# A change to a kernel

A Trainium2 kernel in raw Bass. Each change is traced through the code before it is run; then its result is given, and at the end why.

## The inputs

From the reference program:

~~~python
kernel_name = 'mk_conv_preact_d2_conv_nchw128_1a9ae1'
~~~

The reference program's inputs, by name, type and shape:

~~~text
x: float32 [16, 128, 64, 64]
L0_conv_g_pos: float32 [3, 128, 128, 3, 3]
L0_conv_g_neg: float32 [3, 128, 128, 3, 3]
L0_conv_bias: float32 [128]
L0_conv_input_factor: float32 []
L0_conv_output_factor: float32 []
L1_conv_Wq: float32 [64, 128]
L1_conv_Wk: float32 [64, 128]
L1_conv_Wv: float32 [64, 128]
L1_conv_B: float32 [64, 64]
L1_conv_Wm: float32 [128, 64]
~~~

## The kernel

This version passes the check below. Parts that the changes do not touch are left out, as marked.

~~~python
from contextlib import ExitStack
import concourse.bass as bass
from concourse import mybir
ALU = mybir.AluOpType
ACT = mybir.ActivationFunctionType
F32 = mybir.dt.float32
F16 = mybir.dt.float16
P = 128
B, H, W = 16, 64, 64
NP = 3
IC = 64
GROUP = 4
EPS = 1e-5
ROWS = 16
NG = H // ROWS
PX = ROWS * W
HALF = PX // 2
TP = ROWS // 2
PW = W + 2
STEPS = NG * NP
LAYER2 = 4
LEVELS = 127.0
C = 0.6 / LEVELS
ALPHA = 0.1 * C * C
KAPPA = 1023.0 / (LEVELS + ALPHA * LEVELS ** 3)
WSCALE = 64.0
STEP = 2.0 ** -8
ADC = C * 0.01 / STEP / (KAPPA * WSCALE)
CLIP = 16.0 / STEP
ROUND = 1.5 * 2.0 ** 23
ADC_SCALE = (2 * ADC, ADC, ADC)
ADC_ROUND = (2 * ROUND, ROUND, -ROUND)
ADC_CLIP = (2 * CLIP, CLIP, CLIP)
def conv_layers_kernel(nc, x, g_pos, g_neg, bias, in_factor, out_factor, Wq, Wk, Wv, Bm, Wm, out):
# ... lines 35 to 39 left out
    with ctx:
        def sb(name, shape, dt=F32):
            return ctx.enter_context(nc.sbuf_tensor(name, shape, dt))
        def sem(name):
            return ctx.enter_context(nc.semaphore(name))
        xs = [sb(f"xs{i}", [P, H * W]) for i in range(2)]
        x1 = sb("x1", [P, 2, H * W])
        fh = sb("fh", [P, H + 2, PW], F16)
        fl = sb("fl", [P, H + 2, PW], F16)
        T = [sb(f"T{i}", [P, 2, 4, H // 2, PW], F16) for i in range(2)]
        TH = [t[:, 0] for t in T]
        TL = [t[:, 1] for t in T]
# ... lines 52 to 64 stand in the diff
        mv = two("mv", [P, 2])
        gin = two("gin", [P, GROUP + 1])
        gst = two("gst", [P, 6])
        gmv = two("gmv", [P, 2])
        gv = two("gv", [P, 1])
# ... lines 70 to 81 stand in the diff
        mhalf = sb("mhalf", [P, 1])
        bcol = sb("bcol", [P, 1])
        inf = sb("inf", [P, 1])
        outf = sb("outf", [P, 1])
        fin = sb("fin", [P, 1])
        CK = P * 9
        gp = x1[:, 0, 0:NP * CK]
        gn = x1[:, 1, 0:NP * CK]
        ws = T[1][:, :, :, :, :].rearrange("p a b c d -> p (a b c d)")[:, 0:2 * 9 * 2 * P].bitcast(F32)
        ws = ws.rearrange("p (i y j c) -> p i y j c", i=NP, y=3, j=2)
        wqk_in, wv_in, bm_in, wm_in = (u[0][:, :, :].rearrange("p r w -> p (r w)")[:, n * P:(n + 1) * P]
                                       for n in range(4))
# ... lines 94 to 99 stand in the diff
        small_loaded = sem("small_loaded")
        pads_zero = sem("pads_zero")
        consts_made = sem("consts_made")
        const_step = sem("const_step")
        w_step = sem("w_step")
        w_turned = sem("w_turned")
        w_high = sem("w_high")
        w_done = sem("w_done")
# ... lines 108 to 113 stand in the diff
        mid_mixed = sem("mid_mixed")
        conv_ready = sem("conv_ready")
        rounded = sem("rounded")
        clipped = sem("clipped")
        summed = sem("summed")
        combined = sem("combined")
# ... lines 120 to 124 left out
        squared = sem("squared")
        cubed = sem("cubed")
        f_ready = sem("f_ready")
# ... lines 128 to 132 left out
        aggregated = [sem("aggregated0"), sem("aggregated1")]
        spread = [sem("spread0"), sem("spread1")]
        grouped = [sem("grouped0"), sem("grouped1")]
        gstats = [sem("gstats0"), sem("gstats1")]
        gmean = [sem("gmean0"), sem("gmean1")]
        gvar = [sem("gvar0"), sem("gvar1")]
# ... lines 139 to 147 stand in the diff
        nd_ready = sem("nd_ready")
        rec_ready = sem("rec_ready")
# ... lines 150 to 155 stand in the diff
            values = [v if isinstance(v, int) else eng.to_reg(v) for _, v in waits]
            eng.wait_ge(consts_made, 1)
            for (s, _), v in zip(waits, values):
                eng.wait_ge(s, v)
        def winograd_rows(eng, f, t, g):
            d = [f[:, g * ROWS + k:g * ROWS + k + ROWS - 1:2, :] for k in range(4)]
            rows = slice(g * TP, (g + 1) * TP)
            eng.tensor_tensor(t[:, 0, rows, :], d[0], d[2], ALU.subtract)
            eng.tensor_tensor(t[:, 1, rows, :], d[1], d[2], ALU.add)
            eng.tensor_tensor(t[:, 2, rows, :], d[2], d[1], ALU.subtract)
            return eng.tensor_tensor(t[:, 3, rows, :], d[3], d[1], ALU.subtract)
        block = ctx.enter_context(nc.Block())
        def nth(image, per_image, m, back=0):
            return image * per_image + (m + 1 - back * per_image)
        def phases(eng, phase):
# ... lines 171 to 173 left out
            with eng.Fori(2, B - 3, 2) as p:
                phase(p, 0, True, True, True)
                phase(p + 1, 1, True, True, True)
            phase(B - 2, 0, True, True, True)
            phase(B - 1, 1, True, True, False)
            phase(B, 0, True, False, False)
        @block.sync
        def _(sp):
            def load(image, parity, g):
                cols = slice(g * PX, (g + 1) * PX)
                sp.dma_start(xs[parity][:, cols].rearrange("p (a n) -> p a n", a=1),
                             x_v[:, bass.ds(image, 1), cols]).then_inc(loaded[g], 16)
            def store(image, parity, k):
                sp.wait_ge(second_done, nth(image, NG, k))
                cols = slice(k * PX, (k + 1) * PX)
                sp.dma_start(out_v[:, bass.ds(image, 1), cols],
                             x1[:, parity, cols].rearrange("p (a n) -> p a n", a=1)
# ... lines 191 to 194 left out
            sp.dma_start(bcol[:, :], bias.rearrange("(c a) -> c a", a=1)).then_inc(small_loaded, 16)
            sp.dma_start(inf[:, :], in_factor.partition_broadcast(P)).then_inc(small_loaded, 16)
            sp.dma_start(outf[:, :], out_factor.partition_broadcast(P)).then_inc(small_loaded, 16)
            for i in range(NP):
                sp.dma_start(gp[:, i * CK:(i + 1) * CK], gp_v[:, i, :]).then_inc(g_loaded[i], 16)
                sp.dma_start(gn[:, i * CK:(i + 1) * CK], gn_v[:, i, :]).then_inc(g_loaded[i], 16)
            sp.dma_start(wqk_in[0:IC, :], Wq).then_inc(small_loaded, 16)
            sp.dma_start(wqk_in[IC:P, :], Wk).then_inc(small_loaded, 16)
            sp.dma_start(wv_in[0:IC, :], Wv).then_inc(small_loaded, 16)
            sp.wait_ge(zeroed, 1)
            sp.dma_start(bm_in[0:IC, 0:IC], Bm).then_inc(small_loaded, 16)
            sp.dma_start(bm_in[IC:P, IC:P], Bm).then_inc(small_loaded, 16)
            sp.dma_start(wm_in[:, 0:IC], Wm).then_inc(small_loaded, 16)
            sp.dma_start(wm_in[:, IC:P], Wm).then_inc(small_loaded, 16)
            for g in range(NG - 1):
                load(1, 1, g)
            def phase(p, parity, prev, cur, nxt):
                if not cur and not prev:
                    return
                if nxt:
                    if prev:
                        sp.wait_ge(first_done, nth(p - 1, NG, NG - 1))
                    load(p + 1, 1 - parity, NG - 1)
                for g in range(NG):
                    if nxt and g < NG - 1 and not (isinstance(p, int) and p + 2 >= B):
                        sp.wait_ge(first_done, nth(p, NG, g))
                        load(p + 2, parity, g)
                    if prev:
                        store(p - 1, 1 - parity, g)
            phases(sp, phase)
            for k in range(NG):
                sp.wait_ge(stored[k], 16 * B)
        @block.tensor
        def _(pe):
            pe.wait_ge(consts_made, 1)
            for i in range(NP):
                for y in range(3):
                    n = i * 3 + y
                    pe.wait_ge(w_step, 5 * (i + 1))
                    bank = pairs[n // 2 % 3][:, n % 2, :]
# ... lines 235 to 237 left out
                    for j, src in enumerate((d[:, y, 0], ws[:, i, y, 0], ws[:, i, y, 1], d[:, y, 2])):
                        last = nc.tensor.transpose(bank[:, j * P:(j + 1) * P], src, ident[:, :])
                    last.then_inc(w_turned, 1)
            pe.wait_ge(small_loaded, 16 * 10)
            nc.tensor.transpose(L[0][:, 0:P], wqk_in, ident[:, :])
            nc.tensor.transpose(L[0][:, P:P + IC], wv_in[0:IC, :], ident[0:IC, 0:IC])
            nc.tensor.transpose(L[1][:, 0:P], bm_in, ident[:, :])
            nc.tensor.transpose(L[1][:, P:2 * P], wm_in, ident[:, :]).then_inc(small_turned, 1)
            def taps(out, plane, parity, g, j, fresh):
                rows = slice(g * TP, (g + 1) * TP)
                for y in range(3):
                    wh, wl = WH[:, plane, y, j, :], WL[:, plane, y, j, :]
                    th, tl = TH[parity][:, j, rows, y:y + W], TL[parity][:, j, rows, y:y + W]
                    nc.tensor.matmul(out, wh, th, start=fresh and y == 0, stop=False,
                                     skip_group_check=True)
                    nc.tensor.matmul(out, wh, tl, start=False, stop=False, skip_group_check=True)
                    last = nc.tensor.matmul(out, wl, th, start=False, stop=y == 2,
                                            skip_group_check=True)
                return last
            def middle(p, parity, n, first_image):
                g, i = divmod(n, NP)
# ... lines 259 to 261 left out
                if not first_image or n >= 3:
                    pe.wait_ge(rounded, nth(p, STEPS, n - 3))
                taps(pairs[n % 3][:, 0, :], i, parity, g, 1, True)
                taps(pairs[n % 3][:, 1, :], i, parity, g, 2, True).then_inc(mid_ready, 1)
            def outer(p, parity, n):
                g, i = divmod(n, NP)
                pe.wait_ge(mid_mixed, nth(p, STEPS, n))
                taps(pairs[n % 3][:, 0, :], i, parity, g, 0, False)
                taps(pairs[n % 3][:, 1, :], i, parity, g, 3, False).then_inc(conv_ready, 1)
            def group_stats(which, image):
# ... lines 272 to 333 stand in the diff
            for n in range(9):
                act.wait_ge(w_turned, n + 1)
                i, y = divmod(n, 3)
# ... lines 337 to 342 stand in the diff
                nc.scalar.activation(eb2[d, d], L[1][d, d], ACT.Exp).then_inc(b_exp, 1)
            def level(image, parity, q):
                if q == 0:
                    act.wait_ge(scale_ready, nth(image, 1, 0))
                b = q % 2
                if not (isinstance(image, int) and image == 0 and q < 2):
                    act.wait_ge(fl_ready, nth(image, NG, q - 2))
                    act.wait_ge(fh_ready, nth(image, NG, q - 2))
                nc.scalar.activation(lv[b][:, :], xs[parity][:, q * PX:(q + 1) * PX], ACT.Identity,
                                     bias=bi1[:, :], scale=sc1[:, :]).then_inc(leveled, 1)
# ... lines 353 to 367 stand in the diff
                if not first_image or n >= NP:
                    act.wait_ge(first_done, nth(p, NG, n // NP - 1))
                nc.scalar.activation(u[i][:, :, :].rearrange("p (t e) w -> p e t w", e=2),
                                     pairs[n % 3][:, :, :].rearrange("p e (t w) -> p e t w", w=W),
                                     ACT.Identity, bias=ADC_ROUND[i],
                                     scale=ADC_SCALE[i]).then_inc(rounded, 1)
# ... lines 374 to 391 stand in the diff
                        adc_round(p - 1, STEPS - 1, False)
                    elif n > 0 and cur:
# ... lines 394 to 405 stand in the diff
                dve.wait_ge(g_loaded[i], 32)
                gi = gp[:, i * CK:(i + 1) * CK]
                d = gi.rearrange("p (c y x) -> p y x c", y=3, x=3)
                nc.vector.tensor_tensor(gi, gi, gn[:, i * CK:(i + 1) * CK], ALU.subtract).then_inc(w_step, 1)
                dve.wait_ge(w_step, 5 * i + 1)
                nc.vector.tensor_tensor(esum, d[:, :, 0, :], d[:, :, 2, :], ALU.add).then_inc(w_step, 1)
                dve.wait_ge(w_step, 5 * i + 2)
                nc.vector.tensor_scalar(esum, esum, 0.5, None, ALU.mult).then_inc(w_step, 1)
                dve.wait_ge(w_step, 5 * i + 3)
                for j in range(2):
                    nc.vector.scalar_tensor_tensor(out=ws[:, i, :, j, :], in0=d[:, :, 1, :], scalar=0.5 - j, in1=esum,
                                                   op0=ALU.mult, op1=ALU.add).then_inc(w_step, 1)
                dve.wait_ge(w_step, 5 * i + 5)
            for n in range(3 * NP):
                i, y = divmod(n, 3)
                dve.wait_ge(w_high, n + 1)
                nc.vector.scalar_tensor_tensor(out=WL[:, i, y, :, :].rearrange("p j o -> p (j o)"),
# ... lines 423 to 433 stand in the diff
                    c = 2 * g + h
                    last = nc.vector.bn_stats(st[:, c, :], src[:, c * HALF:(c + 1) * HALF])
                last.then_inc(stats_in[which], 1)
                if g == NG - 1:
                    waits_apart(dve, (stats_in[which], nth(image, NG, NG - 1)))
                    nc.vector.bn_aggr(mv[which][:, :], st[:, :, :].rearrange("p a b -> p (a b)")
                                      ).then_inc(aggregated[which], 1)
            def group_moments(which, image):
                dve.wait_ge(grouped[which], nth(image, 1, 0))
                nc.vector.bn_stats(gst[which][:, :], L[which][:, 0:GROUP]).then_inc(gstats[which], 1)
                waits_apart(dve, (gstats[which], nth(image, 1, 0)))
                nc.vector.bn_aggr(gmv[which][:, :], gst[which][:, :]).then_inc(gmean[which], 1)
                dve.wait_ge(gmean[which], nth(image, 1, 0))
                nc.vector.tensor_scalar(gv[which][:, :], L[which][:, GROUP:GROUP + 1], 1.0 / GROUP, gmv[which][:, 1:2],
                                        ALU.mult, ALU.add).then_inc(gvar[which], 1)
            def stats_x(image, parity, g):
                dve.wait_ge(loaded[g], nth(image, 16, 15))
                channel_stats(0, xs[parity], image, g)
            def quantise(image, q):
                b = q % 2
                dve.wait_ge(leveled, nth(image, NG, q))
# ... lines 455 to 466 stand in the diff
                    dve.wait_ge(fl_ready, nth(image, NG, NG - 1, 1))
                rows = slice(1 + q * ROWS, 1 + (q + 1) * ROWS)
                nc.vector.tensor_scalar(fh[:, rows, 1:1 + W], lv[b][:, :].rearrange("p (r w) -> p r w", w=W),
                                        ROUND, ROUND, ALU.add, ALU.subtract).then_inc(fh_ready, 1)
            def rows_high(image, parity, g):
                dve.wait_ge(fh_ready, nth(image, NG, min(g + 1, NG - 1)))
                if not (isinstance(image, int) and image < 2):
# ... lines 474 to 480 stand in the diff
            def clip(p, n):
                i = n % NP
                dve.wait_ge(rounded, nth(p, STEPS, n))
                nc.vector.tensor_scalar(u[i][:, :, :], u[i][:, :, :], ADC_ROUND[i] - ADC_CLIP[i],
                                        ADC_ROUND[i] + ADC_CLIP[i], ALU.max, ALU.min).then_inc(clipped, 1)
            def finish_group(p, parity, g):
                uu = [t[:, :, :].rearrange("p r w -> p (r w)") for t in u]
                cols = slice(g * PX, (g + 1) * PX)
                dve.wait_ge(clipped, nth(p, STEPS, NP * g + 2))
                nc.vector.tensor_tensor(uu[1], uu[1], uu[2], ALU.add).then_inc(summed, 1)
                dve.wait_ge(summed, nth(p, NG, g))
                nc.vector.scalar_tensor_tensor(out=uu[1], in0=uu[0], scalar=ADC_ROUND[0], in1=uu[1],
                                               op0=ALU.subtract, op1=ALU.add).then_inc(combined, 1)
                dve.wait_ge(combined, nth(p, NG, g))
                dve.wait_ge(biased, nth(p, NG, g))
                if g == 0 and not (isinstance(p, int) and p < 2):
                    for k in range(NG):
                        dve.wait_ge(stored[k], nth(p, 16, 15, 2))
# ... lines 499 to 565 stand in the diff
            c = const_step
            nc.gpsimd.memset(ident[:, :], 0.0).then_inc(c, 1)
            nc.gpsimd.memset(gsum[:, :], 0.0).then_inc(c, 1)
            nc.gpsimd.memset(mask[:, :], 0.0).then_inc(c, 1)
            nc.gpsimd.memset(mhalf[:, :], -0.5).then_inc(c, 1)
# ... lines 571 to 576 left out
            for j in range(GROUP):
                for k in range(GROUP):
                    nc.gpsimd.tensor_tensor(gs[:, :, j], gs[:, :, j], iv[:, :, k], ALU.add).then_inc(c, 1)
                    pool.wait_ge(c, 6 + GROUP * j + k)
            for k in range(P // GROUP):
                nc.gpsimd.tensor_tensor(mask[:, :], mask[:, :], iv[:, k, :], ALU.add).then_inc(c, 1)
                pool.wait_ge(c, 22 + k)
            pool.wait_ge(small_loaded, 16 * 10)
            nc.gpsimd.tensor_scalar(inf[:, :], inf[:, :], LEVELS, None, ALU.mult).then_inc(consts_made, 1)
            pool.wait_ge(consts_made, 1)
            def spread_stats(which, image):
                waits_apart(pool, (aggregated[which], nth(image, 1, 0)))
                nc.gpsimd.tensor_scalar(gin[which][:, 0:GROUP], mask[:, :], mv[which][:, 0:1], None, ALU.mult)
                nc.gpsimd.tensor_copy(gin[which][:, GROUP:GROUP + 1], mv[which][:, 1:2]).then_inc(spread[which], 1)
            def inverse_std(which, image):
                s = pool_step[which]
                waits_apart(pool, (gvar[which], nth(image, 1, 0)))
                nc.gpsimd.tensor_scalar(rs[which][:, :], gv[which][:, :], EPS, None, ALU.add).then_inc(s, 1)
                pool.wait_ge(s, nth(image, 2, 0))
                nc.gpsimd.tensor_tensor(rs[which][:, :], rs[which][:, :], mhalf[:, :], ALU.pow).then_inc(s, 1)
            def scale_x(image):
                inverse_std(0, image)
                pool.wait_ge(pool_step[0], nth(image, 2, 1))
                if not (isinstance(image, int) and image == 0):
                    pool.wait_ge(leveled, nth(image, NG, NG - 1, 1))
                nc.gpsimd.tensor_tensor(sc1[:, :], rs[0][:, :], inf[:, :], ALU.mult).then_inc(scale_made, 1)
# ... lines 603 to 613 stand in the diff
                if q == 0 and not (isinstance(image, int) and image == 0):
                    pool.wait_ge(tl_ready, nth(image, NG, NG - 1, 1))
                nc.gpsimd.tensor_tensor(fl[:, rows, 1:1 + W], lv[q % 2][:, :].rearrange("p (r w) -> p r w", w=W),
                                        fh[:, rows, 1:1 + W], ALU.subtract).then_inc(fl_ready, 1)
            def rows_low(image, parity, g):
                pool.wait_ge(fl_ready, nth(image, NG, min(g + 1, NG - 1)))
                if not (isinstance(image, int) and image < 2):
# ... lines 621 to 645 stand in the diff
_INS = ["x", "L0_conv_g_pos", "L0_conv_g_neg", "L0_conv_bias", "L0_conv_input_factor", "L0_conv_output_factor",
        "L1_conv_Wq", "L1_conv_Wk", "L1_conv_Wv", "L1_conv_B", "L1_conv_Wm"]
_OUT = ((B, P, H, W), "float32")
def kernel(**inputs):
    import numpy as _np
# ... lines 651 to 655 left out
    for name in _INS:
        a = _np.atleast_1d(_np.ascontiguousarray(inputs[name]))
        arrays[f"in_{name}_dram"] = a
        args.append(nc.dram_tensor(f"in_{name}_dram", a.shape, _mybir.dt.from_np(a.dtype), kind="ExternalInput").ap())
    shape, dtype = _OUT
    args.append(nc.dram_tensor("out_0_dram", shape, _mybir.dt.from_np(_np.dtype(dtype)), kind="ExternalOutput").ap())
# ... lines 662 to 664 left out
~~~

## The check

Each version is built for the chip and then run in the instruction-level simulator with its race detector on. The run must end, and the outputs must be finite and agree with the reference within bounds. A version can fail by a data race, a semaphore race, a deadlock, NaN or inf, wrong values, a read of memory that it has not written, or a refusal by the build. The simulator fills memory that was never written with NaN and refuses most reads of bytes that still belong to an earlier tile.

## Change 1, to the kernel above

~~~diff
--- before.py
+++ after.py
@@ -52,13 +52,30 @@
         WH = sb("WH", [P, NP, 3, 4, P], F16)
         WL = sb("WL", [P, NP, 3, 4, P], F16)
         lv = [sb(f"lv{i}", [P, PX]) for i in range(2)]
-        nn = [sb(f"nn{i}", [P, PX], F16) for i in range(2)]
-        m2 = [sb(f"m2{i}", [P, HALF]) for i in range(2)]
+        nn = sb("nn", [P, PX], F16)
+        m2 = sb("m2", [P, HALF])
         u = [sb(f"u{i}", [P, ROWS, W]) for i in range(NP)]
-        ek = sb("ek", [P, HALF])
-        ekv = sb("ekv", [P, HALF])
-        rec = sb("rec", [P, HALF])
-        o2 = sb("o2", [P, HALF])
+        zf = sb("zf", [P, HALF])
+        last_t = T[0][:, :, :, :, :].rearrange("p a b c d -> p (a b c d)")
+        last_f = fh[:, :, :].rearrange("p r w -> p (r w)")
+        def work(name, dt, size):
+            own = sb(name, [P, size], dt)
+            half_words = size * (2 if dt == F32 else 1)
+            out = [own[:, :]]
+            for k in range(1, NG):
+                src, at = (last_f, free_f) if name in ("sa", "sb") else (last_t, free_t)
+                piece = src[:, at[0]:at[0] + half_words]
+                out.append(piece.bitcast(F32) if dt == F32 else piece)
+                at[0] += half_words
+            return out
+        free_t, free_f = [0], [0]
+        zh = work("zh", F16, PX)
+        zl = work("zl", F16, PX)
+        ek = work("ek", F32, HALF)
+        ekv = work("ekv", F32, HALF)
+        rec = work("rec", F32, HALF)
+        sa = work("sa", F16, HALF)
+        sbb = work("sb", F16, HALF)
         def two(name, shape):
             return [sb(f"{name}{i}", shape) for i in range(2)]
         st12 = two("st", [P, 2 * NG, 6])
@@ -70,12 +87,11 @@
         rs = two("rs", [P, 1])
         sc1 = sb("sc1", [P, 1])
         bi1 = sb("bi1", [P, 1])
-        ngm2 = sb("ngm2", [P, 1])
-        b3 = sb("b3", [P, 3])
-        wqkv = sb("wqkv", [P, 3 * IC])
-        wn = sb("wn", [P, 3 * IC])
+        bi2 = sb("bi2", [P, 1])
+        wqkv = [sb(f"wqkv{i}", [P, 3 * IC], F16) for i in range(2)]
         eb2 = sb("eb2", [P, P])
-        wmT = sb("wmT", [P, P])
+        wmh = sb("wmh", [P, P], F16)
+        wml = [sb(f"wml{i}", [P, P], F16) for i in range(2)]
         ident = sb("ident", [P, P])
         gsum = sb("gsum", [P, P])
         mask = sb("mask", [P, GROUP])
@@ -94,6 +110,7 @@
         esum = lv[0][:, 0:3 * P].rearrange("p (y c) -> p y c", y=3)
         pairs = [ctx.enter_context(nc.psum_tensor(f"pair{i}", [P, 2, HALF], F32)) for i in range(3)]
         L = [ctx.enter_context(nc.psum_tensor(f"L{i}", [P, HALF], F32)) for i in range(2)]
+        banks = [[t[:, :] for t in L]] + [[t[:, 0, :], t[:, 1, :]] for t in pairs]
         loaded = [sem(f"loaded{g}") for g in range(NG)]
         stored = [sem(f"stored{g}") for g in range(NG)]
         g_loaded = [sem(f"g_loaded{i}") for i in range(NP)]
@@ -108,6 +125,7 @@
         zeroed = sem("zeroed")
         b_exp = sem("b_exp")
         small_turned = sem("small_turned")
+        small_high = sem("small_high")
         small_done = sem("small_done")
         mid_ready = sem("mid_ready")
         m2_copied = sem("m2_copied")
@@ -139,9 +157,10 @@
         pool_step = [sem("pool_step0"), sem("pool_step1")]
         scale_made = sem("scale_made")
         scale_ready = sem("scale_ready")
-        wn_ready = sem("wn_ready")
-        bias_ready = sem("bias_ready")
-        bias_copied = sem("bias_copied")
+        z_scale = sem("z_scale")
+        zf_ready = sem("zf_ready")
+        zl_ready = sem("zl_ready")
+        zh_ready = sem("zh_ready")
         kv_ready = sem("kv_ready")
         exp_ready = sem("exp_ready")
         ekv_ready = sem("ekv_ready")
@@ -150,6 +169,8 @@
         ratio_ready = sem("ratio_ready")
         q_ready = sem("q_ready")
         o_ready = sem("o_ready")
+        o_high = sem("o_high")
+        o_low = sem("o_low")
         mix_ready = sem("mix_ready")
         second_done = sem("second_done")
         def waits_apart(eng, *waits):
@@ -272,62 +293,66 @@
                 pe.wait_ge(spread[which], nth(image, 1, 0))
                 nc.tensor.matmul(L[which][:, 0:GROUP + 1], gsum[:, :], gin[which][:, :],
                                  start=True, stop=True).then_inc(grouped[which], 1)
-            def both(bank, lhsT, rhs):
-                for h in range(2):
-                    last = nc.tensor.matmul(bank[h * IC:(h + 1) * IC, :], lhsT, rhs[h],
-                                            start=True, stop=True, skip_group_check=True)
+            def project(bank, cols, w):
+                high, low = (t[:, cols * IC:(cols + 1) * IC] for t in wqkv)
+                for m, (lhsT, rhs) in enumerate(((high, zh[w]), (low, zh[w]), (high, zl[w]))):
+                    for h in range(2):
+                        last = nc.tensor.matmul(bank[h * IC:(h + 1) * IC, :], lhsT,
+                                                rhs[:, h * HALF:(h + 1) * HALF], start=m == 0,
+                                                stop=m == 2, skip_group_check=True)
                 return last
-            def bias_products(image):
-                pe.wait_ge(wn_ready, nth(image, 1, 0))
-                for j in range(3):
-                    last = both(L[1][:, j:j + 1], wn[:, j * IC:(j + 1) * IC], [ngm2[:, :]] * 2)
-                last.then_inc(bias_ready, 1)
-            def halves(image_parity, k):
-                return [x1[:, image_parity, (2 * k + h) * HALF:(2 * k + h + 1) * HALF] for h in range(2)]
-            def keys_values(image, parity, k, nxt):
-                if k == 0:
-                    pe.wait_ge(bias_copied, nth(image, 1, 0))
-                    if nxt:
-                        pe.wait_ge(gvar[0], nth(image, 1, 0, -2))
-                else:
+            def keys_values(image, k, w, nxt):
+                pe.wait_ge(zh_ready, nth(image, NG, k))
+                pe.wait_ge(zl_ready, nth(image, 2 * NG, 2 * k + 1))
+                if k and not w:
                     pe.wait_ge(second_done, nth(image, NG, k - 1))
-                both(L[0], wn[:, IC:2 * IC], halves(parity, k))
-                both(L[1], wn[:, 2 * IC:3 * IC], halves(parity, k)).then_inc(kv_ready, 1)
-            def numerator_denominator(image, k):
+                if k == 0 and nxt:
+                    pe.wait_ge(gvar[0], nth(image, 1, 0, -2))
+                if w:
+                    pe.wait_ge(rounded, STEPS * B)
+                project(banks[w][0], 1, w)
+                project(banks[w][1], 2, w).then_inc(kv_ready, 1)
+            def numerator_denominator(image, k, w):
                 pe.wait_ge(exp_ready, nth(image, NG, k))
-                nc.tensor.matmul(L[0][:, :], eb2[:, :], ek[:, :], start=True, stop=True)
+                nc.tensor.matmul(banks[w][0], eb2[:, :], ek[w], start=True, stop=True)
                 pe.wait_ge(ekv_ready, nth(image, NG, k))
-                nc.tensor.matmul(L[1][:, :], eb2[:, :], ekv[:, :], start=True, stop=True).then_inc(nd_ready, 1)
-            def queries(image, parity, k):
+                nc.tensor.matmul(banks[w][1], eb2[:, :], ekv[w], start=True, stop=True).then_inc(nd_ready, 1)
+            def queries(image, k, w):
                 pe.wait_ge(rec_ready, nth(image, NG, k))
-                both(L[0], wn[:, 0:IC], halves(parity, k)).then_inc(q_ready, 1)
-            def mix(image, k):
-                pe.wait_ge(o_ready, nth(image, NG, k))
-                nc.tensor.matmul(L[1][:, :], wmT[0:IC, :], o2[0:IC, :], start=True, stop=True)
-                nc.tensor.matmul(L[0][:, :], wmT[IC:P, :], o2[IC:P, :], start=True, stop=True).then_inc(mix_ready, 1)
+                project(banks[w][0], 0, w).then_inc(q_ready, 1)
+            def mix(image, k, w):
+                pe.wait_ge(o_low, nth(image, NG, k))
+                for h, src in ((0, sa[w]), (1, sbb[w])):
+                    out = banks[w][1 - h]
+                    nc.tensor.matmul(out, wmh[:, :], src, start=True, stop=False)
+                    last = nc.tensor.matmul(out, wml[h][:, :], src, start=False, stop=True)
+                last.then_inc(mix_ready, 1)
             def phase(p, parity, prev, cur, nxt):
                 first_image = isinstance(p, int) and p == 0
                 if first_image:
                     pe.wait_ge(w_done, 9)
                     pe.wait_ge(small_done, 1)
                 for n in range(STEPS):
+                    k, late = divmod(n - LAYER2, 2)
+                    second = prev and cur and n >= LAYER2
                     if cur:
                         middle(p, parity, n, first_image)
-                    if prev and n == 2:
-                        group_stats(1, p - 1)
-                    if prev and n == 3:
-                        bias_products(p - 1)
-                    k, late = divmod(n - LAYER2, 2)
-                    if prev and n >= LAYER2:
-                        queries(p - 1, 1 - parity, k) if late else keys_values(p - 1, 1 - parity, k, nxt)
+                    if second:
+                        queries(p - 1, k, 0) if late else keys_values(p - 1, k, 0, nxt)
                     if n == 0 and prev:
                         outer(p - 1, 1 - parity, STEPS - 1)
                     elif n > 0 and cur:
                         outer(p, parity, n - 1)
+                    if prev and n == 2:
+                        group_stats(1, p - 1)
                     if nxt and n == 3:
                         group_stats(0, p + 1)
-                    if prev and n >= LAYER2:
-                        mix(p - 1, k) if late else numerator_denominator(p - 1, k)
+                    if second:
+                        mix(p - 1, k, 0) if late else numerator_denominator(p - 1, k, 0)
+                if not cur and prev:
+                    for stage in (lambda i, k, w: keys_values(i, k, w, False), numerator_denominator, queries, mix):
+                        for k in range(NG):
+                            stage(p - 1, k, k)
             phases(pe, phase)
         @block.scalar
         def _(act):
@@ -337,6 +362,8 @@
                 nc.scalar.activation(WH[:, i, y, :, :].rearrange("p j o -> p (j o)"), pairs[n // 2 % 3][:, n % 2, :],
                                      ACT.Identity, scale=WSCALE).then_inc(w_high, 1)
             act.wait_ge(small_turned, 1)
+            nc.scalar.activation(wqkv[0][:, :], L[0][:, 0:3 * IC], ACT.Identity, scale=WSCALE)
+            nc.scalar.activation(wmh[:, :], L[1][:, P:2 * P], ACT.Identity, scale=WSCALE).then_inc(small_high, 1)
             act.wait_ge(zeroed, 2)
             for h in range(2):
                 d = slice(h * IC, (h + 1) * IC)
@@ -353,15 +380,15 @@
             def cubic(image, q):
                 b = q % 2
                 act.wait_ge(quantised, nth(image, NG, q))
-                nc.scalar.activation(lv[b][:, :], nn[b][:, :], ACT.Square).then_inc(squared, 1)
+                nc.scalar.activation(lv[b][:, :], nn[:, :], ACT.Square).then_inc(squared, 1)
                 act.wait_ge(squared, nth(image, NG, q))
                 nc.scalar.activation(lv[b][:, :], lv[b][:, :], ACT.Identity, bias=KAPPA,
                                      scale=KAPPA * ALPHA).then_inc(cubed, 1)
             def copy_m2(p, n, first_image):
                 act.wait_ge(mid_ready, nth(p, STEPS, n))
-                if not first_image or n >= 2:
-                    act.wait_ge(mid_mixed, nth(p, STEPS, n - 2))
-                nc.scalar.copy(m2[n % 2][:, :], pairs[n % 3][:, 1, :]).then_inc(m2_copied, 1)
+                if not first_image or n >= 1:
+                    act.wait_ge(mid_mixed, nth(p, STEPS, n - 1))
+                nc.scalar.copy(m2[:, :], pairs[n % 3][:, 1, :]).then_inc(m2_copied, 1)
             def adc_round(p, n, first_image):
                 i = n % NP
                 act.wait_ge(conv_ready, nth(p, STEPS, n))
@@ -374,18 +401,33 @@
             def add_bias(p, parity, g):
                 xg = xs[parity][:, g * PX:(g + 1) * PX]
                 nc.scalar.activation(xg, xg, ACT.Identity, bias=bcol[:, :]).then_inc(biased, 1)
-            def exponent(image, k):
+            def z_high(image, parity, k, w):
+                if k == 0:
+                    act.wait_ge(z_scale, nth(image, 1, 0))
+                if not w:
+                    act.wait_ge(q_ready, nth(image, NG, k - 1))
+                nc.scalar.activation(zh[w], x1[:, parity, k * PX:(k + 1) * PX], ACT.Identity,
+                                     bias=bi2[:, :], scale=rs[1][:, :]).then_inc(zh_ready, 1)
+            def exponent(image, k, w):
                 act.wait_ge(kv_ready, nth(image, NG, k))
-                nc.scalar.activation(ek[:, :], L[0][:, :], ACT.Exp, bias=b3[:, 1:2]).then_inc(exp_ready, 1)
+                nc.scalar.activation(ek[w], banks[w][0], ACT.Exp, scale=1.0 / WSCALE).then_inc(exp_ready, 1)
+            def gated_high(image, k, w):
+                act.wait_ge(o_ready, nth(image, NG, k))
+                nc.scalar.copy(sa[w][0:IC, :], rec[w][0:IC, :])
+                nc.scalar.copy(sbb[w][IC:P, :], rec[w][IC:P, :]).then_inc(o_high, 1)
             def phase(p, parity, prev, cur, nxt):
                 first_image = isinstance(p, int) and p == 0
                 for n in range(STEPS):
+                    k, late = divmod(n - LAYER2, 2)
+                    second = prev and cur and n >= LAYER2
                     if cur:
                         copy_m2(p, n, first_image)
-                    if prev and n >= LAYER2 and (n - LAYER2) % 2 == 0:
-                        exponent(p - 1, (n - LAYER2) // 2)
+                    if second:
+                        gated_high(p - 1, k, 0) if late else exponent(p - 1, k, 0)
                     if cur and n % NP == 2:
                         add_bias(p, parity, n // NP)
+                    if prev and cur and n in (3, 5, 7, 9):
+                        z_high(p - 1, 1 - parity, (n - 3) // 2, 0)
                     if nxt and n >= 4 and n % 2 == 0:
                         level(p + 1, 1 - parity, (n - 4) // 2)
                     if n == 0 and prev:
@@ -394,12 +436,20 @@
                         adc_round(p, n - 1, first_image)
                     if nxt and n >= 5 and n % 2 == 1:
                         cubic(p + 1, (n - 5) // 2)
+                if not cur and prev:
+                    for k in range(NG):
+                        z_high(p - 1, 1 - parity, k, k)
+                    for stage in (exponent, gated_high):
+                        for k in range(NG):
+                            stage(p - 1, k, k)
             act.wait_ge(consts_made, 1)
             phases(act, phase)
         @block.vector
         def _(dve):
             nc.vector.memset(bm_in, 0.0).then_inc(zeroed, 1)
             nc.vector.memset(eb2[:, :], 0.0).then_inc(zeroed, 1)
+            for h in range(2):
+                nc.vector.memset(wml[h][:, :], 0.0).then_inc(zeroed, 1)
             for t in (fh, fl):
                 nc.vector.memset(t[:, :, :], 0.0).then_inc(pads_zero, 1)
             for i in range(NP):
@@ -423,11 +473,17 @@
                                                in0=pairs[n // 2 % 3][:, n % 2, :], scalar=WSCALE,
                                                in1=WH[:, i, y, :, :].rearrange("p j o -> p (j o)"),
                                                op0=ALU.mult, op1=ALU.subtract).then_inc(w_done, 1)
-            dve.wait_ge(small_turned, 1)
-            nc.vector.tensor_copy(wqkv[:, :], L[0][:, 0:3 * IC])
             dve.wait_ge(b_exp, 2)
+            dve.wait_ge(small_high, 1)
             nc.vector.tensor_scalar(fin[:, :], outf[:, :], 2.0 * STEP, None, ALU.mult)
-            nc.vector.tensor_copy(wmT[:, :], L[1][:, P:2 * P]).then_inc(small_done, 1)
+            nc.vector.scalar_tensor_tensor(out=wqkv[1][:, :], in0=L[0][:, 0:3 * IC], scalar=WSCALE,
+                                           in1=wqkv[0][:, :], op0=ALU.mult, op1=ALU.subtract)
+            dve.wait_ge(zeroed, 4)
+            for h in range(2):
+                rows = slice(h * IC, (h + 1) * IC)
+                last = nc.vector.scalar_tensor_tensor(out=wml[h][rows, :], in0=L[1][rows, P:2 * P], scalar=WSCALE,
+                                                      in1=wmh[rows, :], op0=ALU.mult, op1=ALU.subtract)
+            last.then_inc(small_done, 1)
             def channel_stats(which, src, image, g):
                 st = st12[which]
                 for h in range(2):
@@ -455,12 +511,12 @@
                 nc.vector.tensor_scalar(lv[b][:, :], lv[b][:, :], ROUND, ROUND - LEVELS, ALU.add, ALU.max
                                         ).then_inc(clip_lo, 1)
                 dve.wait_ge(clip_lo, nth(image, NG, q))
-                nc.vector.tensor_scalar(nn[b][:, :], lv[b][:, :], ROUND + LEVELS, ROUND, ALU.min, ALU.subtract
+                nc.vector.tensor_scalar(nn[:, :], lv[b][:, :], ROUND + LEVELS, ROUND, ALU.min, ALU.subtract
                                         ).then_inc(quantised, 1)
             def split_f(image, q):
                 b = q % 2
                 dve.wait_ge(cubed, nth(image, NG, q))
-                nc.vector.tensor_tensor(lv[b][:, :], lv[b][:, :], nn[b][:, :], ALU.mult).then_inc(f_ready, 1)
+                nc.vector.tensor_tensor(lv[b][:, :], lv[b][:, :], nn[:, :], ALU.mult).then_inc(f_ready, 1)
                 dve.wait_ge(f_ready, nth(image, NG, q))
                 if q == 0 and not (isinstance(image, int) and image == 0):
                     dve.wait_ge(th_ready, nth(image, NG, NG - 1, 1))
@@ -474,7 +530,7 @@
                     dve.wait_ge(conv_ready, nth(image, STEPS, STEPS - 1, 2))
                 winograd_rows(nc.vector, fh, TH[parity], g).then_inc(th_ready, 1)
             def mix_middle(p, n):
-                pair, m = pairs[n % 3], m2[n % 2]
+                pair, m = pairs[n % 3], m2
                 dve.wait_ge(m2_copied, nth(p, STEPS, n))
                 nc.vector.tensor_tensor(pair[:, 1, :], pair[:, 0, :], m[:, :], ALU.subtract)
                 nc.vector.tensor_tensor(pair[:, 0, :], pair[:, 0, :], m[:, :], ALU.add).then_inc(mid_mixed, 1)
@@ -499,67 +555,84 @@
                 nc.vector.scalar_tensor_tensor(out=x1[:, parity, cols], in0=uu[1], scalar=fin[:, :],
                                                in1=xs[parity][:, cols], op0=ALU.mult, op1=ALU.add
                                                ).then_inc(first_done, 1)
+            def stats_x1(p, parity, g):
                 dve.wait_ge(first_done, nth(p, NG, g))
                 channel_stats(1, x1[:, parity, :], p, g)
-            def copy_biases(image):
-                dve.wait_ge(bias_ready, nth(image, 1, 0))
-                nc.vector.tensor_copy(b3[:, :], L[1][:, 0:3]).then_inc(bias_copied, 1)
-            def weighted_values(image, k):
+            def weighted_values(image, k, w):
                 dve.wait_ge(exp_ready, nth(image, NG, k))
-                nc.vector.scalar_tensor_tensor(out=ekv[:, :], in0=L[1][:, :], scalar=b3[:, 2:3], in1=ek[:, :],
-                                               op0=ALU.add, op1=ALU.mult).then_inc(ekv_ready, 1)
-            def ratio(image, k):
+                nc.vector.scalar_tensor_tensor(out=ekv[w], in0=banks[w][1], scalar=1.0 / WSCALE, in1=ek[w],
+                                               op0=ALU.mult, op1=ALU.mult).then_inc(ekv_ready, 1)
+            def ratio(image, k, w):
                 dve.wait_ge(nd_ready, nth(image, NG, k))
-                nc.vector.reciprocal(rec[:, :], L[0][:, :]).then_inc(rec_ready, 1)
+                nc.vector.reciprocal(rec[w], banks[w][0]).then_inc(rec_ready, 1)
                 dve.wait_ge(rec_ready, nth(image, NG, k))
-                nc.vector.tensor_tensor(rec[:, :], L[1][:, :], rec[:, :], ALU.mult).then_inc(ratio_ready, 1)
-            def gate(image, k):
+                nc.vector.tensor_tensor(rec[w], banks[w][1], rec[w], ALU.mult).then_inc(ratio_ready, 1)
+            def gate(image, k, w):
                 dve.wait_ge(q_ready, nth(image, NG, k))
                 dve.wait_ge(ratio_ready, nth(image, NG, k))
-                nc.vector.scalar_tensor_tensor(out=o2[:, :], in0=L[0][:, :], scalar=b3[:, 0:1], in1=rec[:, :],
-                                               op0=ALU.add, op1=ALU.mult).then_inc(o_ready, 1)
-            def second_residual(image, parity, k):
+                nc.vector.scalar_tensor_tensor(out=rec[w], in0=banks[w][0], scalar=1.0 / WSCALE, in1=rec[w],
+                                               op0=ALU.mult, op1=ALU.mult).then_inc(o_ready, 1)
+            def gated_low(image, k, w):
+                dve.wait_ge(o_high, nth(image, NG, k))
+                nc.vector.tensor_tensor(sa[w][IC:P, :], rec[w][0:IC, :], sa[w][0:IC, :], ALU.subtract)
+                nc.vector.tensor_tensor(sbb[w][0:IC, :], rec[w][IC:P, :], sbb[w][IC:P, :], ALU.subtract
+                                        ).then_inc(o_low, 1)
+            def second_residual(image, parity, k, w):
                 dve.wait_ge(mix_ready, nth(image, NG, k))
                 for h in range(2):
                     xh = x1[:, parity, (2 * k + h) * HALF:(2 * k + h + 1) * HALF]
-                    last = nc.vector.tensor_tensor(xh, L[1 - h][:, :], xh, ALU.add)
+                    last = nc.vector.scalar_tensor_tensor(out=xh, in0=banks[w][1 - h], scalar=1.0 / WSCALE,
+                                                          in1=xh, op0=ALU.mult, op1=ALU.add)
                 last.then_inc(second_done, 1)
             def phase(p, parity, prev, cur, nxt):
                 for n in range(STEPS):
                     k, late = divmod(n - LAYER2, 2)
+                    second = prev and cur and n >= LAYER2
+                    m, image, mpar = (n - 2, p, parity) if n >= 2 else (n - 2 + STEPS, p - 1, 1 - parity)
+                    have = cur if n >= 2 else prev
+                    whole = have and m % NP == NP - 1
                     if cur:
                         mix_middle(p, n)
-                    if prev and n >= LAYER2:
-                        gate(p - 1, k) if late else weighted_values(p - 1, k)
-                    if n < 2 and prev:
-                        clip(p - 1, n - 2 + STEPS)
-                        if n == 1:
-                            finish_group(p - 1, 1 - parity, NG - 1)
-                    elif n >= 2 and cur:
-                        clip(p, n - 2)
-                        if (n - 2) % NP == NP - 1:
-                            finish_group(p, parity, (n - 2) // NP)
+                    if second:
+                        gate(p - 1, k, 0) if late else weighted_values(p - 1, k, 0)
+                    if prev and n == 3:
+                        group_moments(1, p - 1)
+                    if nxt and n < NG:
+                        stats_x(p + 1, 1 - parity, n)
+                    if have:
+                        clip(image, m)
+                    if second and late:
+                        gated_low(p - 1, k, 0)
+                    if whole:
+                        finish_group(image, mpar, m // NP)
+                    if second:
+                        second_residual(p - 1, 1 - parity, k, 0) if late else ratio(p - 1, k, 0)
+                    if whole:
+                        stats_x1(image, mpar, m // NP)
                     if cur and n == 0:
                         split_f(p, 3)
                         rows_high(p, parity, 1)
                     if cur and n in (2, 3):
                         rows_high(p, parity, n)
-                    if prev and n == 3:
-                        copy_biases(p - 1)
-                    if nxt and n < NG:
-                        stats_x(p + 1, 1 - parity, n)
                     if nxt and n in (5, 7, 9, 11):
                         quantise(p + 1, (n - 5) // 2)
                     if nxt and n in (6, 8, 10):
                         split_f(p + 1, (n - 6) // 2)
                     if nxt and n == 9:
                         rows_high(p + 1, 1 - parity, 0)
-                    if prev and n == 2:
-                        group_moments(1, p - 1)
                     if nxt and n == 3:
                         group_moments(0, p + 1)
-                    if prev and n >= LAYER2:
-                        second_residual(p - 1, 1 - parity, k) if late else ratio(p - 1, k)
+                if not cur and prev:
+                    for k in range(NG):
+                        weighted_values(p - 1, k, k)
+                    for k in range(NG):
+                        ratio(p - 1, k, k)
+                    for k in range(NG):
+                        gate(p - 1, k, k)
+                    for k in range(NG):
+                        gated_low(p - 1, k, k)
+                    for k in range(NG):
+                        second_residual(p - 1, 1 - parity, k, k)
             phases(dve, phase)
         @block.gpsimd
         def _(pool):
@@ -603,11 +676,25 @@
                 waits_apart(pool, (scale_made, nth(image, 1, 0)))
                 nc.gpsimd.tensor_scalar(bi1[:, :], gmv[0][:, 0:1], sc1[:, :], -1.0, ALU.mult, ALU.mult
                                         ).then_inc(scale_ready, 1)
-            def scale_weights(image):
+            def scale_z(image):
                 inverse_std(1, image)
                 waits_apart(pool, (pool_step[1], nth(image, 2, 1)))
-                nc.gpsimd.tensor_scalar(wn[:, :], wqkv[:, :], rs[1][:, :], None, ALU.mult)
-                nc.gpsimd.tensor_scalar(ngm2[:, :], gmv[1][:, 0:1], -1.0, None, ALU.mult).then_inc(wn_ready, 1)
+                nc.gpsimd.tensor_scalar(bi2[:, :], gmv[1][:, 0:1], rs[1][:, :], -1.0, ALU.mult, ALU.mult
+                                        ).then_inc(z_scale, 1)
+            def z_low(image, parity, k, w):
+                for h in range(2):
+                    c = 2 * k + h
+                    if c == 0:
+                        waits_apart(pool, (z_scale, nth(image, 1, 0)))
+                    else:
+                        waits_apart(pool, (zl_ready, nth(image, 2 * NG, c - 1)))
+                    nc.gpsimd.tensor_scalar(zf[:, :], x1[:, parity, c * HALF:(c + 1) * HALF], rs[1][:, :],
+                                            bi2[:, :], ALU.mult, ALU.add).then_inc(zf_ready, 1)
+                    pool.wait_ge(zf_ready, nth(image, 2 * NG, c))
+                    pool.wait_ge(zh_ready, nth(image, NG, k))
+                    cols = slice(h * HALF, (h + 1) * HALF)
+                    nc.gpsimd.tensor_tensor(zl[w][:, cols], zf[:, :], zh[w][:, cols], ALU.subtract
+                                            ).then_inc(zl_ready, 1)
             def low_part(image, q):
                 pool.wait_ge(fh_ready, nth(image, NG, q))
                 rows = slice(1 + q * ROWS, 1 + (q + 1) * ROWS)
@@ -621,25 +708,35 @@
                     pool.wait_ge(conv_ready, nth(image, STEPS, STEPS - 1, 2))
                 winograd_rows(nc.gpsimd, fl, TL[parity], g).then_inc(tl_ready, 1)
             def phase(p, parity, prev, cur, nxt):
+                second = prev and cur
                 if cur:
                     low_part(p, 3)
                 if prev:
                     spread_stats(1, p - 1)
                 if cur:
                     rows_low(p, parity, 2)
-                if prev:
-                    scale_weights(p - 1)
                 if nxt:
                     spread_stats(0, p + 1)
+                if prev:
+                    scale_z(p - 1)
+                if second:
+                    z_low(p - 1, 1 - parity, 0, 0)
+                if nxt:
+                    scale_x(p + 1)
                 if cur:
                     rows_low(p, parity, 3)
+                for q in range(NG):
+                    if second and q:
+                        z_low(p - 1, 1 - parity, q, 0)
+                    if nxt and q == NG - 1:
+                        rows_low(p + 1, 1 - parity, 0)
+                    if nxt and q < NG - 1:
+                        low_part(p + 1, q)
                 if nxt:
-                    scale_x(p + 1)
-                    low_part(p + 1, 0)
-                    low_part(p + 1, 1)
-                    rows_low(p + 1, 1 - parity, 0)
-                    low_part(p + 1, 2)
                     rows_low(p + 1, 1 - parity, 1)
+                if prev and not cur:
+                    for k in range(NG):
+                        z_low(p - 1, 1 - parity, k, k)
             pool.wait_ge(small_done, 1)
             pool.wait_ge(pads_zero, 2)
             phases(pool, phase)
~~~

### Trace

1. Hunks in order.
 - Buffers: `nn` and `m2` become single. `zf`, `zh`, `zl`, `ek`, `ekv`, `rec`, `sa`, `sbb` come from `work`, with copies 1..3 laid over `T[0]` and `fh`.
 - Constants: `bi2`, `wqkv` and `wml` as pairs, `wmh`; `ngm2`, `b3`, `wn`, `wmT`, `o2` go.
 - `banks`: `L`, then the three `pairs`.
 - Semaphores: `small_high`, `z_scale`, `zf_ready`, `zl_ready`, `zh_ready`, `o_high`, `o_low` arrive; `wn_ready`, `bias_ready`, `bias_copied` go.
 - PE: `project`, new `keys_values`, `queries`, `mix`, and a tail loop over `w`.
 - ACT: fp16 weights, `copy_m2` wait, `z_high`, `gated_high`, tail.
 - DVE: two memsets on `zeroed`, low weights, reordered phase, `gated_low`, `stats_x1`, tail.
 - Pool: `scale_z`, `z_low`, reordered phase.

2. Do the aliases fit? `T[0]` has 2*4*32*66 = 16896 fp16 elements per partition. Three pieces of 1024 half-words for each of `zh`, `zl`, `ek`, `ekv`, `rec` make 15360. `fh` has 66*66 = 4356, and `sa` and `sb` take 6*512 = 3072. Both fit.

3. Can a tail write hit a live `T[0]`? Image 14 is the last with parity 0, and `phase(B - 1, 1, True, True, False)` makes no image 16. In the tail ACT has already waited in `adc_round(p - 1, STEPS - 1, False)` for the last convolution of image 15, which PE issues after image 14's. The Trainium skill's TensorE page states that MATMULs complete in program order, so the reads of `T[0]` are over.

4. Single `nn`: `quantise` q=1 at n=7 follows `split_f` q=0 at n=6 on the same DVE queue, and `split_f` waits for `cubed`, after ACT's Square read, and for `f_ready`, after its own read of `nn`. Single `m2`: `copy_m2(n)` waits for `mid_mixed` of n-1; at n=1 of image 0 that value is 1. Both reuses are ordered.

5. Weight prologue: ACT reads `L[0]` and `L[1]` and raises `small_high`; DVE waits `b_exp` 2 and `small_high` 1 before reading the same banks. `zeroed` counts 1 (`bm_in`), 2 (`eb2`), 3 and 4 (`wml`), all from one queue; the waits for 1, 2 and 4 match. The zero rows of `wml` are written before PE reads all 128 rows.

6. Removed `bias_copied`: it kept `keys_values` from overwriting `L[1]` before DVE read its statistics. The new `pe.wait_ge(zh_ready, ...)` depends on `z_scale`, which depends on `gvar[1]`. The protection remains.

7. `gated_low` reads two SBUF inputs starting at partition 0 and writes at 64, then the mirror image. The inputs share a start quadrant, so the VectorE hang condition does not arise. `sa` holds high rows 0-63 and low rows 64-127, and `wmh` has the same transposed `Wm` in both halves, so the product is consistent.

8. In `project`, the two h outputs occupy partitions 0-63 and 64-127 of a bank. The zero region of `start` is per bank and quadrant by the Trainium skill's PSUM page, so neither clears the other.

9. Queue orders: can they wait on each other? Take a phase with `prev`, `cur` and `nxt` all true, such as p=2 in the `Fori`; image I = p-1 is in layer two, p+1 is being prepared.
 - Step n=3: ACT runs `z_high(I, k=0)` after `z_scale`; Pool raised that in `scale_z`, after `gvar[1]` from DVE's `group_moments(1, p - 1)` at n=3. Pool's `z_low(…, 0, 0)` raises `zl_ready` to 8I+2.
 - Step n=4: PE `keys_values` k=0 waits `zl_ready` at 8I+2 and `gvar[0]`; both come. `scale_x(p + 1)` also gets `gvar[0]`. k=0 proceeds.
 - Step n=5: `queries`, `gate`, `gated_high`, `gated_low`, `mix`, `second_residual` for k=0 run in that order across the queues. ACT's `z_high` k=1 waits for `q_ready` of k=0, which is raised. DVE ends with `quantise(p + 1, 0)`.

10. Step n=6, with k = (6-4)//2 = 1 and late = 0. Who supplies `zl_ready` 8I+4, which PE needs by `pe.wait_ge(zl_ready, nth(image, 2 * NG, 2 * k + 1))`? Only `z_low` with k=1. Pool's order is:
 - `rows_low(p, parity, 3)`
 - loop q=0: no `z_low` (condition `second and q`), then `low_part(p + 1, 0)`
 - loop q=1: `z_low(p - 1, 1 - parity, 1, 0)`.
 So `low_part(p + 1, 0)` must finish its wait first: `pool.wait_ge(fh_ready, nth(image, NG, q))`, value 4(p+1)+1.

11. Who raises `fh_ready` to that value? Its only printed increment is at the end of `split_f`. Image p has brought it to 4(p+1) by `split_f(p, 3)` at n=0. The next is `split_f(p + 1, 0)`, from `if nxt and n in (6, 8, 10)`, thus DVE at n=6, near the end of the iteration. No earlier DVE call raises it.

12. What precedes it in DVE's iteration 6? `mix_middle(p, 6)`, then `weighted_values(p - 1, 1, 0)`, which starts with `dve.wait_ge(exp_ready, nth(image, NG, k))`, value 4I+2. ACT's `exponent` k=1 at n=6 raises that after `act.wait_ge(kv_ready, nth(image, NG, k))`, value 4I+2. PE raises `kv_ready` only after `keys_values` k=1, which waits for step 10's `zl_ready`.

13. Could some surplus count open the loop? `zl_ready` gets exactly two per `z_low`, so after k=0 it stands at 8I+2, below 8I+4. `kv_ready` and `exp_ready` stand at 4I+1. `fh_ready` stands at 4(p+1). Each wait is one true step short, and all four queues issue in program order. The cycle closes: DVE `weighted_values` k=1 → ACT `exponent` k=1 → PE `keys_values` k=1 → Pool `z_low` k=1 behind `low_part(p + 1, 0)` → DVE `split_f(p + 1, 0)`.

14. Weighing: aliasing, PSUM groups, weight setup and single buffers all closed. The cycle of steps 10 to 13 depends on no timing, occurs in the first phase with all three flags true, and comes before any tail code. The forecast is that the kernel stops with DVE, ACT, PE and Pool waiting on each other, well before any output of the last images is compared.

Verdict before the run: it deadlocks (chance of passing: 3 in 100).

### Result

The version deadlocked.

~~~text
DeadlockException: Deadlock detected!
simulate(): machine quiescent with 11 timeline(s) still parked — deadlock:
  Core 0: DVE waits for ACT, ACT waits for PE, PE waits for PL, PL waits for DVE.
  The program has branches, so an instruction said to be still to come may never run.
  Core 0: DVE is stuck at I-5341 (TensorScalarPtr, kernel.py:563): exp_ready (Sem167) is 1 and must be >= 2. ACT I-4212 (Activation, kernel.py:413) would add 1, but ACT is stuck at it; 22 more instructions would add to it.
  Core 0: ACT is stuck at I-4212 (Activation, kernel.py:413): kv_ready (Sem166) is 1 and must be >= 2. PE I-1076 (Matmult, kernel.py:300) would add 1, but comes 12 instructions after I-1064, where PE is stuck; 22 more instructions would add to it.
  Core 0: PE is stuck at I-1064 (EventSemaphore, just before kernel.py:300): zl_ready (Sem164) is 2 and must be >= 4. PL I-6886 (TensorTensor, kernel.py:696) would add 1, but comes 5 instructions after I-6879, where PL is stuck; 45 more instructions would add to it.
  Core 0: PL is stuck at I-687
~~~

## Trying a fix

Steps 10 to 13 found this: DVE parks on `exp_ready` 1 of 2, ACT on `kv_ready` 1 of 2, PE on `zl_ready` 2 of 4; the PL line is cut. The repair must issue `z_low` q+1 before `low_part` q, for all three pairs.

~~~diff
--- before.py
+++ after.py
@@ -726,12 +726,11 @@
                 if cur:
                     rows_low(p, parity, 3)
-                for q in range(NG):
-                    if second and q:
+                for q in range(1, NG):
+                    if second:
                         z_low(p - 1, 1 - parity, q, 0)
-                    if nxt and q == NG - 1:
-                        rows_low(p + 1, 1 - parity, 0)
-                    if nxt and q < NG - 1:
-                        low_part(p + 1, q)
+                    if nxt:
+                        low_part(p + 1, q - 1)
                 if nxt:
+                    rows_low(p + 1, 1 - parity, 0)
                     rows_low(p + 1, 1 - parity, 1)
                 if prev and not cur:
~~~

`z_low` k=1, 2, 3 now needs only `z_high` at ACT's n=5, 7, 9, and each precedes the `low_part` that waits for `split_f` at DVE's n=6, 8, 10. `level` q=2 and q=3 still get `fl_ready` from `low_part` 0 and 1, issued before `z_low` 2 and 3 respectively. Counts are unchanged. The remaining risk is a race or wrong value in the tail, which the deadlock hid; the aliases and semaphore chains there appear ordered. Chance of passing: 85 in 100.

The patched version passed the check.

The run confirms that the reordered loop ends without deadlock or race and agrees with the reference; it was not run on a chip. The patch cures the fault and gives up no part of the change. "needs only `z_high`" is false: each of these `z_low` calls also waits for `zl_ready` and `zf_ready`, which Pool raises itself, and k=2 and 3 stand behind `low_part` 0 and 1, hence behind DVE's `split_f` at n=6 and n=8.

## Why change 1 failed

The rule comes from the code and the message: each engine works through its own program in order, so a wait blocks every later increment on that engine.

Before the change Pool's layer-two work was `spread_stats(1, p - 1)` and `scale_weights`, once per phase and ahead of `low_part(p + 1, 0)`. On Pool's queue, nothing that layer two needed in a phase stood behind a `low_part` wait for image p+1.

A chip would hang too (not run): the Trainium skill's page on debugging hangs names unsatisfiable semaphore waits as a cause.

The trace in hindsight. The forecast was right; steps 10 to 13 decided it and hold. Step 1 is wrong to list `zf` among the buffers from `work`: `zf = sb("zf", [P, HALF])` is a single buffer with no copies over `T[0]` or `fh`, and step 2 rightly leaves it out of the sum. Step 6 misnames what `bias_copied` guarded: DVE's `copy_biases` read the bias products in `L[1][:, 0:3]`, which the change drops, not the statistics; its conclusion that the statistics stay protected holds. Step 9 took p=2 as its sample; the targets place the stop at p=1, whose call likely stands in left-out lines, as step 14's "first phase with all three flags true" allows. The deadlock left step 3's tail and the aliasing claims untested; the patched version shares those lines and passed.

To carry over. When work is inserted between existing calls on one engine's queue, list for each wait ahead of it which step of the other engines raises the semaphore, and check that neither this step nor anything ahead of it on its own queue needs the inserted work, directly or through further waits.
